# A change to a kernel

A Trainium2 kernel in raw Bass. Each change is traced through the code before it is run; then its result is given, and at the end why.

## The inputs

From the reference program:

~~~python
kernel_name = 'mk_seq_postln_d2_jaxref_r8_bf52e7'
~~~

The reference program's inputs, by name, type and shape:

~~~text
L0_attn_x: float32 [1, 2048, 128]
L0_attn_W_DKV: float32 [128, 32]
L0_attn_W_UK: float32 [32, 128]
L0_attn_W_UV: float32 [32, 128]
L0_attn_W_UQ: float32 [128, 128]
L0_attn_W_O: float32 [128, 128]
L0_ffn_weight_fp8: float32 [128, 128]
L0_ffn_bias: float32 [128]
L0_ffn_input_scale: float32 [1]
L0_ffn_weight_scale: float32 [1]
L1_attn_gamma: float32 [128]
L1_attn_beta: float32 [128]
L1_attn_W_proj: float32 [128, 128]
L1_attn_b_proj: float32 [128]
L1_attn_W_fc: float32 [128, 128]
L1_attn_b_fc: float32 [128]
L1_attn_W_bc: float32 [128, 128]
L1_attn_b_bc: float32 [128]
L1_attn_W_x1: float32 [128, 96]
L1_attn_b_x1: float32 [96]
L1_attn_W_dt1: float32 [64, 128]
L1_attn_b_dt1: float32 [128]
L1_attn_A_log1: float32 [128, 16]
L1_attn_D1: float32 [128]
L1_attn_W_x2: float32 [128, 96]
L1_attn_b_x2: float32 [96]
L1_attn_W_dt2: float32 [64, 128]
L1_attn_b_dt2: float32 [128]
L1_attn_A_log2: float32 [128, 16]
L1_attn_D2: float32 [128]
L1_ffn_Wqkv: float32 [6, 128, 3072]
L1_ffn_q_scale: float32 [6, 64]
L1_ffn_k_scale: float32 [6, 64]
L1_ffn_Wo: float32 [6, 1024, 128]
L1_ffn_ln_g: float32 [6, 128]
L1_ffn_ln_b: float32 [6, 128]
L1_ffn_W1: float32 [6, 128, 682]
L1_ffn_b1: float32 [6, 682]
L1_ffn_W2: float32 [6, 341, 128]
L1_ffn_b2: float32 [6, 128]
~~~

## The kernel

This version passes the check below. Parts that the changes do not touch are left out, as marked.

~~~python
from collections import namedtuple
from contextlib import ExitStack
import concourse.bass as bass
from concourse import mybir
ALU = mybir.AluOpType
ACT = mybir.ActivationFunctionType
AX = mybir.AxisListType
F32 = mybir.dt.float32
BF16 = mybir.dt.bfloat16
U32 = mybir.dt.uint32
P = 128
T = 2048
TILES = T // P
CH = 512
CHUNKS = T // CH
BASE = 8
def need(eng, counter, count):
    eng.wait_ge(counter, count + BASE)
# ... lines 19 to 23 left out
def start_counters(nc, counters):
    with nc.Block() as block:
        @block.sync
        def _(sp):
            for c in counters:
                sp.sem_inc(c, BASE)
# ... lines 30 to 41 left out
def ln_center(dve, s, c, k, x, mean):
    need(dve, s.ln_mean, k + 1)
    dve.tensor_tensor(c.ln_cen[:, :], x, mean, ALU.subtract).then_inc(s.ln_centered, 1)
def ln_scale(dve, s, c, k, out):
    need(dve, s.ln_sd, k + 1)
    dve.reciprocal(c.ln_rs[:, :], c.ln_sd[:, :]).then_inc(s.ln_rstd, 1)
    need(dve, s.ln_rstd, k + 1)
    dve.tensor_tensor(out, c.ln_cen[:, :], c.ln_rs[:, :], ALU.mult).then_inc(s.ln_done, 1)
# ... lines 50 to 63 left out
def load_early(sp, early):
    for dst, src in early.loads:
        sp.dma_start(dst, src).then_inc(early.loaded, 16)
class Common:
    def __init__(self, nc, ctx):
        def sb(name, shape, dt=F32):
            return ctx.enter_context(nc.sbuf_tensor(name, shape, dt))
# ... lines 71 to 73 left out
        self.ident_bf = sb("ident_bf", [P, P], BF16)
# ... lines 75 to 81 left out
        self.ps = ctx.enter_context(nc.psum_tensor("ps", [P, 8, CH], F32))
def load_phase(nc, c, x, ident):
    with ExitStack() as ctx:
# ... lines 85 to 88 left out
        def _(sp):
# ... lines 90 to 92 left out
        def _(pool):
# ... lines 94 to 99 left out
        def _(pe):
# ... lines 101 to 107 left out
        def _(dve):
            dve.wait_ge(s.ident, 16)
            dve.tensor_copy(c.ident_bf[:, :], c.ident[:, :])
# ... lines 111 to 113 left out
AHEADS = 16
AD = P // AHEADS
LATENT = 32
PAIRS = AHEADS // 2
MROWS = 8
USED = MROWS + 6 * AD
Q_PART = (0, 0, 1, 1, 0, 2)
K_PART = (0, 1, 0, 1, 2, 0)
VW = AD + 1
A_SCALE = AD ** -0.5
UNITS = [4 * (b + 1) for b in range(CHUNKS)]
STEP_UNITS = 2 * sum(UNITS)
STEPS = [(0, b) for b in range(CHUNKS)] + [(1, b) for b in reversed(range(CHUNKS))]
def units_before(st):
    return sum(UNITS[b] for _, b in STEPS[:st])
def project_phase(nc, c, m, w_dkv, w_uk, w_uv, w_uq, ones_rows, q_stack, k_stack):
    with ExitStack() as ctx:
        def sb(name, shape, dt=F32):
            return ctx.enter_context(nc.sbuf_tensor("ap_" + name, shape, dt))
        WD = sb("WD", [P, LATENT])
        WK = sb("WK", [LATENT, P])
        WV = sb("WV", [LATENT, P])
        WQ = sb("WQ", [P, P])
        CT = sb("CT", [LATENT, T])
# ... lines 138 to 141 left out
        s = Counters(nc, ctx, "ap_", "w ones zeroed filled latent ckept vdone vkept proj first rest second third stored")
        block = ctx.enter_context(nc.Block())
        @block.sync
        def _(sp):
            for dst, src in ((WD, w_dkv), (WK, w_uk), (WV, w_uv), (WQ, w_uq)):
                sp.dma_start(dst[:, :], src).then_inc(s.w, 16)
            sp.dma_start(ONES[:, :], ones_rows).then_inc(s.ones, 16)
            stacks = (q_stack, k_stack)
# ... lines 150 to 152 left out
            for i, terms in enumerate((Q_PART, K_PART)):
                sp.wait_ge(s.third, 4 * (i + 1))
                for t, part in enumerate(terms):
                    sp.dma_start(stacks[i][:, MROWS + AD * t:MROWS + AD * (t + 1), :],
# ... lines 157 to 159 left out
        def _(pool):
# ... lines 161 to 163 left out
            pool.tensor_copy(FILL[:, 1, :], ONES[:, 0:1].to_broadcast([P, T])).then_inc(s.filled, 1)
        @block.tensor
        def _(pe):
# ... lines 167 to 178 left out
                    pe.matmul(c.ps[:, 4 + k % 2, :], w[:, :], x, start=True, stop=True).then_inc(s.proj, 1)
            for t in range(TILES):
                if t >= 8:
                    pe.wait_ge(s.vkept, t // 4 - 1)
                mm = pe.matmul(c.ps[:, 6 + (t // 4) % 2, (t % 4) * P:(t % 4 + 1) * P], CT[:, t * P:(t + 1) * P], WV[:, :],
                               start=True, stop=True)
                if t % 4 == 3:
                    mm.then_inc(s.vdone, 1)
        @block.scalar
        def _(act):
            for k in range(8):
                i, b = k // 4, k % 4
                act.wait_ge(s.proj, k + 1)
                act.activation(PART[:, i, 0, CH * b:CH * (b + 1)], c.ps[:, 4 + k % 2, :], ACT.Copy).then_inc(s.first, 1)
                act.wait_ge(s.rest, k + 1)
                act.activation(PART[:, i, 1, CH * b:CH * (b + 1)], REST[:, k % 2, :], ACT.Copy).then_inc(s.second, 1)
        @block.vector
        def _(dve):
            dve.memset(m.va[:, :, :, :], 1.0).then_inc(s.zeroed, 1)
            dve.wait_ge(s.zeroed, 1)
            for b in range(CHUNKS):
                dve.wait_ge(s.latent, b + 1)
                dve.tensor_copy(CT[:, CH * b:CH * (b + 1)], c.ps[0:LATENT, b, :]).then_inc(s.ckept, 1)
            def third(k):
                i, b = k // 4, k % 4
                dve.wait_ge(s.second, k + 1)
                dve.tensor_tensor(PART[:, i, 2, CH * b:CH * (b + 1)], REST[:, k % 2, :],
                                  PART[:, i, 1, CH * b:CH * (b + 1)], ALU.subtract).then_inc(s.third, 1)
            for k in range(8):
                i, b = k // 4, k % 4
                dve.wait_ge(s.first, k + 1)
                if k >= 2:
                    dve.wait_ge(s.third, k - 1)
                dve.tensor_tensor(REST[:, k % 2, :], c.ps[:, 4 + k % 2, :], PART[:, i, 0, CH * b:CH * (b + 1)],
                                  ALU.subtract).then_inc(s.rest, 1)
                if k >= 1:
                    third(k - 1)
            third(7)
            for b in range(CHUNKS):
                dve.wait_ge(s.vdone, b + 1)
# ... lines 219 to 226 stand in the diff
            return ctx.enter_context(nc.sbuf_tensor("ac_" + name, shape, dt))
        QS = sb("QS", [P, 2, T], BF16)
        KS = sb("KS", [P, 2, T], BF16)
# ... lines 230 to 236 stand in the diff
        PT = sb("PT", [P, 4, 2, CH])
        ZERO = sb("ZERO", [P, CH])
        PICK = sb("PICK", [P, CROWS])
# ... lines 240 to 264 stand in the diff
        def _(pool):
# ... lines 266 to 323 stand in the diff
                                      start=True, stop=False, skip_group_check=True)
                for e in range(2):
                    q0 = max(0, j + e - 4 * b) * P
                    for h in range(2):
                        row = 64 * e + 32 * h
                        mm = pe.matmul(c.ps[row:row + VW, 6, q0:CH], VS[:, u, j + e, h * VW:(h + 1) * VW],
# ... lines 330 to 448 stand in the diff
    with ExitStack() as ctx:
        def sb(name, shape, dt=F32):
            return ctx.enter_context(nc.sbuf_tensor("qz_" + name, shape, dt))
        WO = sb("WO", [P, P])
        W8 = sb("W8", [P, P])
        W8T = sb("W8T", [P, P])
        BIAS = sb("BIAS", [P, 1])
        SI = sb("SI", [P, 1])
        SW = sb("SW", [P, 1])
        RSI = sb("RSI", [P, 1])
        SIW = sb("SIW", [P, 1])
        CT = sb("CT", [P, CHUNKS, CH])
        Y = sb("Y", [P, CHUNKS, CH])
        X1 = sb("X1", [P, CHUNKS, CH])
        XQ = sb("XQ", [P, CHUNKS, CH])
        UNIT = sb("UNIT", [P, CH])
        s = Counters(nc, ctx, "qz_", POST_COUNTERS)
        start_counters(nc, s)
        d = Counters(nc, ctx, "qzd_", "w")
        ln = ln_buffers(nc, ctx, c, "qz_ln_")
        one = [c.ps[:, b, :] for b in range(CHUNKS)]
        two = [c.ps[:, CHUNKS + b, :] for b in range(CHUNKS)]
        block = ctx.enter_context(nc.Block())
        def xa(b):
            return c.xa[:, 1 + CH * b:1 + CH * (b + 1)]
        @block.sync
        def _(sp):
            for dst, src in ((WO, w_o), (W8, w8), (BIAS, bias.rearrange("(p a) -> p a", a=1)),
                             (SI, in_scale.rearrange("(a b) -> a b", a=1).broadcast_to([P, 1])),
                             (SW, w_scale.rearrange("(a b) -> a b", a=1).broadcast_to([P, 1]))):
                sp.dma_start(dst[:, :], src).then_inc(d.w, 16)
        @block.tensor
        def _(pe):
            pe.wait_ge(d.w, 80)
            pe.transpose(two[0][:, 0:P], W8[:, :], c.ident[:, :]).then_inc(s.w_turned, 1)
            for b in range(CHUNKS):
                for i in range(4):
                    mm = pe.transpose(one[b][:, i * P:(i + 1) * P], m.ctx[:, 4 * b + i, :], c.ident[:, :])
                mm.then_inc(s.ct_turned, 1)
# ... lines 488 to 505 left out
        def _(act):
            for b in range(CHUNKS):
                need(act, s.ct_turned, b + 1)
                act.activation(CT[:, b, :], one[b], ACT.Copy).then_inc(s.ct_kept, 1)
            for k, var in enumerate((two, one)):
# ... lines 511 to 515 left out
        def _(dve):
            dve.wait_ge(d.w, 80)
            dve.tensor_tensor(SIW[:, :], SI[:, :], SW[:, :], ALU.mult)
            dve.reciprocal(RSI[:, :], SI[:, :]).then_inc(s.scale, 1)
            need(dve, s.scale, 1)
# ... lines 521 to 527 left out
            for b in range(CHUNKS):
# ... lines 529 to 531 left out
                dve.tensor_scalar(xq, X1[:, b, :], RSI[:, 0:1], 448.0, ALU.mult, ALU.min).then_inc(s.clipped, 1)
# ... lines 533 to 538 left out
                dve.tensor_scalar(UNIT[:, :], UNIT[:, :], 2.0 ** -6, 1.5 * 2.0 ** 20, ALU.max, ALU.mult).then_inc(s.unit, 1)
# ... lines 540 to 542 left out
                dve.tensor_tensor(xq, xq, UNIT[:, :], ALU.subtract).then_inc(s.rounded, 1)
            for b in range(CHUNKS):
                need(dve, s.o_done, b + 1)
                dve.tensor_scalar(Y[:, b, :], one[b], SIW[:, 0:1], BIAS[:, 0:1], ALU.mult, ALU.add).then_inc(s.o_kept, 1)
# ... lines 547 to 552 left out
AttentionBuffers = namedtuple("AttentionBuffers", "va ctx")
def attention_and_quant(nc, c, t, ahead=()):
    q_stack = nc.dram_tensor("q_stack", (AHEADS, USED, T), BF16, kind="Internal").ap()
    k_stack = nc.dram_tensor("k_stack", (AHEADS, USED, T), BF16, kind="Internal").ap()
    with ExitStack() as ctx:
        m = AttentionBuffers(va=ctx.enter_context(nc.sbuf_tensor("va", [P, TILES, AHEADS, VW], F32)),
                            ctx=ctx.enter_context(nc.sbuf_tensor("ctx", [P, TILES, P], F32)))
        project_phase(nc, c, m, t["L0_attn_W_DKV"], t["L0_attn_W_UK"], t["L0_attn_W_UV"], t["L0_attn_W_UQ"],
                      t["c_ones_rows"], q_stack, k_stack)
        causal_phase(nc, c, m, q_stack, k_stack, t["c_mask_qk"], t["c_mask_kq"], ahead)
# ... lines 563 to 569 left out
CROW, BROW = 80, 80
# ... lines 571 to 582 left out
def reach(eng, counter, count):
    if count > 0:
        eng.wait_ge(counter, count)
def ssm_weights(nc, ctx, loaded, t):
    def sb(name, shape, dt=F32):
        return ctx.enter_context(nc.sbuf_tensor("sm_" + name, shape, dt))
# ... lines 589 to 601 left out
    for k, (wu, bu) in enumerate((("W_fc", "b_fc"), ("W_bc", "b_bc"))):
# ... lines 603 to 607 left out
        for r, first, n in ((0, DT_RANK + STATES, STATES), (STATES, DT_RANK, BC), (48, DT_RANK, BC), (BROW, DT_RANK, STATES)):
            loads += [(WBC[:, k, r:r + n], t["W_x" + i][:, first:first + n]),
                      (BBC[r:r + n, k:k + 1], col(t["b_x" + i][first:first + n]))]
    return Early((WP, WU, WX, WBC, WDT, VEC, BX, BBC, AL, SEL), loads, loaded)
def pre_uses():
    first = ["mean1", "var1", "proj", "fc0", "fc1", "dt0", "dt1", "dl0", "dl1", "bc0", "bc1"]
    uses = [(n, 0) for n in first]
    for b in range(CHUNKS):
        at = [(MEAN1, 0, "mean1", b + 1), (VAR1, 1, "var1", b + 1), (MEAN2, 2, "mean2", b - 1), (PROJ, 3, "proj", b + 1),
              (VAR2, 4, "var2", b - 1)]
# ... lines 618 to 620 left out
        uses += [(n, k) for _, _, n, k in sorted(at) if 0 <= k < (CHUNKS if n in first else CHUNKS - 1)]
    uses += [("mean2", CHUNKS - 1), ("var2", CHUNKS - 1)]
    return {u: i for i, u in enumerate(uses)}
def ssm_phase(nc, c, x3, w):
    b_rows = nc.dram_tensor("b_rows", (CHUNKS, STATES, 2, CH), F32, kind="Internal").ap()
    with ExitStack() as ctx:
        def sb(name, shape, dt=F32):
            return ctx.enter_context(nc.sbuf_tensor("sm_" + name, shape, dt))
# ... lines 629 to 646 left out
        BCM = sb("BCM", [CROW, 2, CH], BF16)
        BCS = sb("BCS", [CROW, 2, 2, CH], BF16)
# ... lines 649 to 658 left out
        rows = (d.rows0, d.rows1, d.rows2, d.rows3)
        b_loaded = (d.bs0, d.bs1, d.bs2, d.bs3, d.bs4, d.bs5)
        left = (s.pre_left0, s.pre_left1)
        use = pre_uses()
# ... lines 663 to 671 left out
        def left_by(eng, name, b):
            reach(eng, leaves(name, b), use[name, b] // 2 + 1)
        @block.sync
        def _(sp):
            for at in range(-B_AHEAD, ALL_UNITS):
                g = at + B_AHEAD
                if g < ALL_UNITS:
                    b, i = g // UNITS_SSM, g % UNITS_SSM
                    if i == 0:
                        reach(sp, s.states, 2 * b + 2)
                        sp.dma_start(b_rows[b], BCF[BROW:BROW + STATES, :, :]).then_inc(rows[b], 16)
                        sp.wait_ge(rows[b], 16)
# ... lines 684 to 695 left out
        def _(pool):
            pool.memset(HL[:, :], 0.0).then_inc(d.zero, 1)
            def scale1(b):
                reach(pool, s.rs1, b + 1)
                pool.tensor_tensor(CEN1[:, :], CEN1[:, :], RS1[:, :], ALU.mult).then_inc(s.scaled1, 1)
            def skip(b, k):
                reach(pool, s.soft, 2 * b + 1)
                m = pool.tensor_tensor(US[:, k, :], U[:, k, :], VEC[:, 5 + 3 * k:6 + 3 * k].to_broadcast([P, CH]), ALU.mult)
# ... lines 704 to 708 left out
            def gate(b):
                reach(pool, s.sig_done, b + 1)
                pool.tensor_tensor(Z[:, b % 2, :], SG[:, :], PJ[:, :], ALU.mult).then_inc(s.gate, 1)
            def low(b):
                reach(pool, s.bc_mid, 2 * b + 2)
                pool.tensor_tensor(BCS[64:CROW, b % 2, :, :], BCR[64:CROW, :, :], BCM[64:CROW, :, :], ALU.subtract).then_inc(s.bc_done, 1)
                pool.wait_ge(s.bc_done, b + 1)
            def delta(b):
                reach(pool, s.soft, 2 * b + 2)
                pool.tensor_tensor(DX[:, b % 2, :, :], DL[:, b % 2, :, :], U[:, :, :], ALU.mult).then_inc(s.dx, 1)
            def final(b):
                reach(pool, s.rs2, b + 1)
                pool.tensor_tensor(xa(b), CEN2[:, :], RS2[:, :], ALU.mult).then_inc(s.final, 1)
            def times_b(g):
# ... lines 723 to 727 left out
                pool.tensor_tensor(DBU[:, g % 3, :], BS[:, g % B_AHEAD, :], DX[:, b % 2, i // STATES, :], ALU.mult).then_inc(s.dbu_done, 1)
# ... lines 729 to 760 left out
        def _(pe):
# ... lines 762 to 856 left out
        def _(act):
# ... lines 858 to 860 left out
            act.activation(AL[:, :, :], AL[:, :, :], ACT.Exp).then_inc(s.alog, 1)
            act.wait_ge(s.alog, 1)
            act.activation(AL[:, :, :], AL[:, :, :], ACT.Copy, scale=-1.0).then_inc(s.alog, 1)
# ... lines 864 to 872 left out
            def root1(b):
                left_by(act, "var1", b)
                act.activation(RS1[:, :], RS1[:, :], ACT.Exp, scale=-0.5).then_inc(s.rs1, 1)
            def affine(b):
                reach(act, s.scaled1, b + 1)
                act.activation(XN[:, :], CEN1[:, :], ACT.Identity, scale=VEC[:, 0:1], bias=VEC[:, 1:2]).then_inc(s.affined, 1)
# ... lines 879 to 884 left out
            def sigmoid_exp(b):
                reach(act, s.pkept, b + 1)
                act.activation(SA[:, :], SA[:, :], ACT.Exp, scale=-1.0).then_inc(s.sig_e, 1)
# ... lines 888 to 890 left out
            def sigmoid(b):
                reach(act, s.sig_s, b + 1)
                act.activation(SG[:, :], SA[:, :], ACT.Exp).then_inc(s.sig_done, 1)
# ... lines 894 to 901 left out
            def soft_exp(b, part, k):
                reach(act, s.vabs, 4 * b + 2 * part + k + 1)
                act.activation(VA[:, k, :], VA[:, k, :], ACT.Exp, scale=-1.0).then_inc(s.vexp, 1)
# ... lines 905 to 918 left out
            def middle(b, r):
                reach(act, s.bc_rest, b + 1)
                first, dst = ((32, BCS[32:48, b % 2, :, :]), (64, BCM[64:CROW, :, :]))[r]
                act.activation(dst, BCR[first:first + STATES, :, :], ACT.Copy).then_inc(s.bc_mid, 1)
# ... lines 923 to 928 left out
            def root2(b):
                left_by(act, "var2", b)
                act.activation(RS2[:, :], RS2[:, :], ACT.Exp, scale=-0.5).then_inc(s.rs2, 1)
            def decay(g):
# ... lines 933 to 937 left out
                act.activation(c.ps[:, DA_BANK[g % 3], :], DL[:, b % 2, k, :], ACT.Exp, scale=AL[:, k, n:n + 1]).then_inc(s.da_done, 1)
            def carry(g):
                reach(act, s.scanned, g + 1)
                act.activation(HL[:, g % UNITS_SSM:g % UNITS_SSM + 1], HS[:, g % 6, CH - 1:CH], ACT.Copy).then_inc(s.carried, 1)
# ... lines 942 to 1023 left out
        def _(dve):
# ... lines 1025 to 1028 left out
            def center1(b):
                filled("mean1", b)
                dve.tensor_tensor(CEN1[:, :], xa(b), pre("mean1", b), ALU.subtract).then_inc(leaves("mean1", b), 1)
# ... lines 1032 to 1037 left out
            def sigmoid_sum(b):
                reach(dve, s.sig_l, b + 1)
                dve.scalar_tensor_tensor(SA[:, :], PJ[:, :], 0.0, SA[:, :], ALU.min, ALU.subtract).then_inc(s.sig_s, 1)
            def split_rest(b):
                reach(dve, s.states, 2 * b + 2)
                dve.tensor_tensor(BCR[:, :, :], BCF[0:CROW, :, :], BCS[:, b % 2, :, :], ALU.subtract).then_inc(s.bc_rest, 1)
            def gated(b):
                reach(dve, s.y_acc, UNITS_SSM * (b + 1))
                reach(dve, s.gate, b + 1)
                dve.tensor_tensor(ACC[:, :], y_bank, Z[:, b % 2, :], ALU.mult).then_inc(s.gated, 1)
            def total(b):
                reach(dve, s.gated, b + 1)
                dve.scalar_tensor_tensor(ACC[:, :], xa(b), 2.0, ACC[:, :], ALU.mult, ALU.add).then_inc(s.total, 1)
            def center2(b):
                filled("mean2", b)
                dve.tensor_tensor(CEN2[:, :], ACC[:, :], pre("mean2", b), ALU.subtract).then_inc(leaves("mean2", b), 1)
            def scan(g):
# ... lines 1055 to 1059 left out
                dve.tensor_tensor_scan(HS[:, g % 6, :], c.ps[:, DA_BANK[g % 3], :], DBU[:, g % 3, :], HL[:, i:i + 1],
                                       ALU.mult, ALU.add).then_inc(s.scanned, 1)
            def times_c(g):
# ... lines 1063 to 1066 left out
                dve.tensor_tensor(HC[:, g % 4, :], c.ps[:, C_BANK[g % 2], :], HS[:, g % 6, :], ALU.mult).then_inc(s.hc_done, 1)
# ... lines 1068 to 1102 left out
DH = 64
INNER = HEADS * DH
# ... lines 1105 to 1109 left out
GH = HEADS // GROUPS
GD = GH * DH
VCOLS = DH + 1
# ... lines 1113 to 1120 left out
LOCAL_COUNTERS = ("tab_ready qk_done v_done squared v_kept summed roped clamped norm_log norm_a "
                  "scaled rotated kprev turned qk_kept scored maxed exped p_turned pt_kept "
                  "attended recipd o_kept o_turned ot_kept projected resid graded affined gelud gate "
                  "val gated down ffn_done gate_kept ln_mean ln_centered ln_squared ln_var "
                  "ln_eps ln_rstd normed ln_diag ln_spread")
def local_tables(nc, ctx, loaded, rope, mask, kfac):
    def sb(name, shape, dt=F32):
        return ctx.enter_context(nc.sbuf_tensor("lo_" + name, shape, dt))
# ... lines 1129 to 1132 left out
def local_phase(nc, c, wqkv, q_scale, k_scale, wo, ln_g, ln_b, w1, b1, w2, b2, tables):
    with ExitStack() as ctx:
        def sb(name, shape, dt=F32):
            return ctx.enter_context(nc.sbuf_tensor("lo_" + name, shape, dt))
# ... lines 1137 to 1142 left out
        QS = sb("QS", [P, 2, 4 * DH])
        TAB = sb("TAB", [P, 2, 4, GD])
# ... lines 1145 to 1153 left out
        RB = sb("RB", [P, 2, 2 * GD])
# ... lines 1155 to 1158 left out
        NM = sb("NM", [P, 2, GH])
# ... lines 1160 to 1180 left out
        QK_B, T_B, S_B, V_B, PT_B, O_B = (0, 1), 2, 3, 5, 6, 7
# ... lines 1182 to 1186 left out
        o_bank = c.ps[:, O_B, 0:GH * VCOLS].rearrange("p (h e) -> p h e", h=GH)
        ot_bank = c.ps[:, V_B, 0:GD]
        def chunks(eng, chunk, first):
            first()
# ... lines 1191 to 1198 left out
        def _(sp):
            def load_qs(l):
                if l > 0:
                    need(sp, s.tab_ready, TILES * (l - 1))
                for part, src in enumerate((q_scale, k_scale)):
                    row = QS[:, l % 2, :]
                    sp.dma_start(row[:, part * DH:(part + 1) * DH], src[bass.ds(l, 1), :].broadcast_to([P, DH])).then_inc(d.qs, 16)
                    for h in range(2):
                        o = (2 + part) * DH + h * (DH // 2)
                        sp.dma_start(row[:, o:o + DH // 2],
                                     src[bass.ds(l, 1), (1 - h) * (DH // 2):(2 - h) * (DH // 2)]
                                     .broadcast_to([P, DH // 2])).then_inc(d.qs, 16)
            def load_qk(l, g):
                need(sp, s.qk_done, 64 * l - 3 + g)
                src = wqkv[bass.ds(l, 1), :, 0:2 * INNER].rearrange("a p (b n) -> p (a b) n", b=2)
                sp.dma_start(W[:, g, 0:2 * GD].rearrange("p (b n) -> p b n", b=2),
                             src[:, :, GD * g:GD * (g + 1)]).then_inc(qk_slices[g], 16)
            def load_v(l, g):
                src = wqkv[bass.ds(l, 1), :, 2 * INNER + GD * g:2 * INNER + GD * (g + 1)].rearrange("a p n -> p (a n)")
                sp.dma_start(W[:, g, 2 * GD:3 * GD], src).then_inc(v_slices[g], 16)
            def load_wo(l):
                need(sp, s.projected, TILES * l)
                sp.dma_start(WO[:, :, :], wo[bass.ds(l, 1), :, :].rearrange("a (k p) n -> p (a k) n", p=P)).then_inc(d.wo, 16)
            def load_ffn(l):
                need(sp, s.ffn_done, CHUNKS * l)
                sp.dma_start(W1[:, :], w1[bass.ds(l, 1), :, :].rearrange("a p n -> (a p) n")).then_inc(d.ffn, 16)
                sp.dma_start(W2[:, 0:2, :], w2[bass.ds(l, 1), 0:256, :].rearrange("a (k p) n -> p (a k) n", p=P)).then_inc(d.ffn, 16)
                sp.dma_start(W2[0:HID - 256, 2, :], w2[bass.ds(l, 1), 256:HID, :].rearrange("a p n -> (a p) n")).then_inc(d.ffn, 16)
                for i, src in enumerate((ln_g, ln_b, b2)):
                    sp.dma_start(VEC[:, i:i + 1], src[bass.ds(l, 1), :].rearrange("a p -> p a")).then_inc(d.ffn, 16)
                for half in range(2):
                    for j, (h0, w) in enumerate(HPART):
                        sp.dma_start(B1[0:w, half, j:j + 1],
                                     b1[bass.ds(l, 1), half * HID + h0:half * HID + h0 + w].rearrange("a p -> p a")).then_inc(d.ffn, 16)
            def stage(m, l, j):
                need(sp, s.ffn_done, l * CHUNKS + j // 4 - 3)
                for rows, first in ((slice(0, 64), 1), (slice(64, P), 0)):
                    sp.dma_start(XS[rows, j % 2, :], c.xa[rows, (j % TILES) * P + first:(j % TILES) * P + first + P]).then_inc(staged[j % 2], 16)
            def shift(k, ch):
                need(sp, s.resid, k * 4 + 4)
                need(sp, s.ln_centered, k)
                for rows, first in ((slice(0, 64), 1), (slice(64, P), 0)):
                    sp.dma_start(XS2[rows, :], c.xb[rows, ch * CH + first:ch * CH + first + CH]).then_inc(d.shifted, 16)
            def window(n, j, g):
                G, par = n * 4 + g, j % 2
                need(sp, s.v_kept, G + 1)
                need(sp, s.attended, G - 7)
                sp.dma_start(VA[WIN:SPAN, par, g, :, :], VT[0:HALF, g, :, :]).then_inc(windows[g], 16)
                sp.dma_start(VB[0:SPAN, par, g, :, :], VT[WIN:P, g, :, :]).then_inc(windows[g], 16)
                need(sp, s.attended, G - 3)
                sp.dma_start(VA[0:WIN, 1 - par, g, :, :], VT[P - WIN:P, g, :, :]).then_inc(windows[g], 16)
            def layer(l, first=False, last=False):
                for j in range(TILES):
                    n = l * TILES + j
                    for g in range(GROUPS):
                        window(n, j, g)
                        if not last and j * 4 + g >= 58 and j * 4 + g < 62:
                            load_qk(l + 1, j * 4 + g - 58)
                        if not last and j == TILES - 1:
                            load_v(l + 1, g)
                        if j % 4 == 1 and g == 0 and not (first and j == 1):
                            shift(l * CHUNKS + j // 4 - 1, (j // 4 - 1) % CHUNKS)
                        if not first and j == 1 and g == 1:
                            load_wo(l)
                        if not first and j == 4 and g == 3:
                            load_ffn(l)
                        if not last and j == 8 and g == 1:
                            load_qs(l + 1)
                        if g == 3 and not (last and j >= TILES - 2):
# ... lines 1268 to 1278 left out
            for l in range(LAYERS):
                layer(l, first=l == 0, last=l == LAYERS - 1)
            shift(ALL_CHUNKS - 1, CHUNKS - 1)
        @block.gpsimd
        def _(pool):
# ... lines 1284 to 1290 left out
            def keep_prev(G, g):
                need(pool, s.scored, G - 3)
                pool.tensor_tensor(QKB[:, g, 2:4, 0:WIN], QKB[:, g, 2:4, P:KEYS],
                                   KFAC[:, :].unsqueeze(2).to_broadcast([P, 2, WIN]), ALU.mult).then_inc(s.kprev, 1)
# ... lines 1295 to 1297 left out
            def scale(G, par):
# ... lines 1299 to 1302 left out
            def table(m, k, j, part):
# ... lines 1304 to 1309 left out
                mm = pool.tensor_tensor(TAB[:, j % 2, part, :].rearrange("p (h e) -> p h e", h=GH), row, qs, ALU.mult)
# ... lines 1311 to 1345 left out
            def first():
# ... lines 1347 to 1352 left out
        def _(pe):
            pe.wait_ge(tables.loaded, 48)
            pe.wait_ge(d.vec, 1)
            def attend(G, n, par, g, slot, p, ffn):
                need(pe, s.pt_kept, G + 1)
                pe.wait_ge(windows[g], n * 48 + 48)
                if ffn is not None:
                    piece_left(p, ffn)
                for h in range(GH):
                    for b, v in enumerate((VA, VB)):
                        m = pe.matmul(c.ps[HALF * b:HALF * (b + 1), O_B, h * VCOLS:(h + 1) * VCOLS],
                                      PTS[0:SPAN, par, h * P + HALF * b:h * P + HALF * (b + 1)],
                                      v[0:SPAN, slot, g, h, :], start=True, stop=True, skip_group_check=True)
                m.then_inc(s.attended, 1)
# ... lines 1367 to 1493 left out
            def first():
# ... lines 1495 to 1501 left out
        def _(act):
# ... lines 1503 to 1572 left out
            def first():
# ... lines 1574 to 1580 left out
        def _(dve):
# ... lines 1582 to 1598 left out
            def rope_sin(G, n, par, slot):
# ... lines 1600 to 1602 left out
                src = c.ps[:, QK_B[par], :].rearrange("p (x a e) -> p x a e", a=2, e=DH // 2)[:, :, ::-1, :]
                dst = RB[:, par, :].rearrange("p (x a e) -> p x a e", a=2, e=DH // 2)
# ... lines 1605 to 1614 left out
            def maxes(G, par):
                need(dve, s.scored, G + 1)
                need(dve, s.exped, G - 1)
                dve.tensor_reduce(NM[:, par, :].rearrange("p (i h) -> p h i", h=2),
                                  s_bank.rearrange("p h (i e) -> p h i e", i=2), AX.X, ALU.max,
                                  negate=True).then_inc(s.maxed, 1)
# ... lines 1621 to 1681 left out
            def first():
# ... lines 1683 to 1687 left out
def store_phase(nc, c, x3, out):
    with ExitStack() as ctx:
# ... lines 1690 to 1699 left out
        def _(pe):
# ... lines 1701 to 1712 left out
        def _(act):
# ... lines 1714 to 1718 left out
        def _(dve):
# ... lines 1720 to 1732 left out
        def _(sp):
# ... lines 1734 to 1751 left out
def constants():
# ... lines 1753 to 1755 left out
    half = np.arange(0, DH, 2, dtype=f32)
# ... lines 1757 to 1761 left out
    scale = base[None, :] ** power[:, None]
    both = lambda a: np.concatenate([a, a], -1)
# ... lines 1764 to 1796 left out
~~~

## The check

Each version is built for the chip and then run in the instruction-level simulator with its race detector on. The run must end, and the outputs must be finite and agree with the reference within bounds. A version can fail by a data race, a semaphore race, a deadlock, NaN or inf, wrong values, a read of memory that it has not written, or a refusal by the build. The simulator fills memory that was never written with NaN and refuses most reads of bytes that still belong to an earlier tile.

## Change 1, to the kernel above

~~~diff
--- before.py
+++ after.py
@@ -219,8 +219,34 @@
                 dve.tensor_copy(m.va[:, 4 * b:4 * b + 4, :, 0:AD],
                                 c.ps[:, 6 + b % 2, :].rearrange("p (t h e) -> p t h e", t=4, e=AD)).then_inc(s.vkept, 1)
 CROWS = 32 + VW
+ALL_STEPS = [(p, b) for p in range(PAIRS) for b in (range(CHUNKS) if p % 2 == 0 else reversed(range(CHUNKS)))]
+FIRST_UNIT = [sum(UNITS[b] for _, b in ALL_STEPS[:st]) for st in range(len(ALL_STEPS) + 1)]
+ROOM = (4, 5, 7)
 CAUSAL_COUNTERS = ("vs_ready p1_scored p1_maxed m_neg m_a m_b m_c m_d m_turned m_kept s_done exped attended "
                    "ctx_left ctx_turned ctx_sum ctx_done")
+def after(eng, counter, count):
+    if count > 0:
+        eng.wait_ge(counter, count)
+ALL_UNITS_AC = FIRST_UNIT[-1]
+STEP_OF = [st for st, (_, b) in enumerate(ALL_STEPS) for _ in range(UNITS[b])]
+PACE = ((0, 4), (1, 12), (8, 24), (20, 40), (36, 56), (236, 256), (292, 308), (304, 316), (312, 320), (320, 320))
+def searched(n):
+    for (n0, a0), (n1, a1) in zip(PACE, PACE[1:]):
+        if n <= n1:
+            return a0 + -(-(a1 - a0) * (n - n0) // (n1 - n0))
+def turned_at(st):
+    ready = min(n for n in range(ALL_UNITS_AC + 1) if searched(n) >= FIRST_UNIT[st + 1])
+    return min(ready + 1, FIRST_UNIT[st] - 1)
+TURN_AT = [turned_at(st) for st in range(len(ALL_STEPS))]
+CONTEXT_AT = [FIRST_UNIT[st + 1] + 2 for st in range(len(ALL_STEPS))]
+def room_uses():
+    uses = [("p1", k) for k in range(2 * searched(0))] + [("max", 0)]
+    for n in range(ALL_UNITS_AC):
+        uses += [("p1", k) for k in range(2 * searched(n), 2 * searched(n + 1))]
+        uses += [("ctx", st) for st in range(len(ALL_STEPS)) if CONTEXT_AT[st] == n]
+        uses += [("max", st) for st in range(len(ALL_STEPS)) if TURN_AT[st] == n]
+    uses += [("ctx", len(ALL_STEPS) - 1)]
+    return {u: (ROOM[k % 3], uses[k - 3] if k >= 3 else None) for k, u in enumerate(uses)}
 def causal_phase(nc, c, m, q_stack, k_stack, mask_qk, mask_kq, ahead):
     with ExitStack() as ctx:
         def sb(name, shape, dt=F32):
@@ -230,7 +256,7 @@
         VS = sb("VS", [P, 2, TILES, 2 * VW])
         MQK = sb("MQK", [P, P], BF16)
         MKQ = sb("MKQ", [P, P], BF16)
-        PM = sb("PM", [P, CHUNKS, 4, 2])
+        PM = sb("PM", [P, 2, CHUNKS, 4, 2])
         NM = sb("NM", [P, 4, 2])
         NR = sb("NR", [P, 4, 2])
         M3 = sb("M3", [P, 4, P], BF16)
@@ -240,25 +266,25 @@
         CX = sb("CX", [P, CH])
         LI = sb("LI", [P, 4, 2])
         s = Counters(nc, ctx, "ac_", CAUSAL_COUNTERS)
-        start_counters(nc, s)
         d = Counters(nc, ctx, "acd_", "stack0 stack1 masks zero")
         stack = (d.stack0, d.stack1)
-        m_bank = c.ps[:, 7, :].bitcast(BF16)
-        o_bank = c.ps[:, 7, CH // 2:CH // 2 + 4 * CROWS]
         m3 = M3[:, :, :].rearrange("p t (s r) -> p t s r", s=2)
+        room = room_uses()
+        STEPS = range(len(ALL_STEPS))
         block = ctx.enter_context(nc.Block())
+        def bank(kind, k):
+            return c.ps[:, room[kind, k][0], :]
         @block.sync
         def _(sp):
             sp.dma_start(MQK[:, :], mask_qk).then_inc(d.masks, 16)
             sp.dma_start(MKQ[:, :], mask_kq).then_inc(d.masks, 16)
-            with sp.Fori(0, PAIRS // 2) as it:
-                for u in range(2):
-                    need(sp, s.ctx_done, it * len(STEPS) + CHUNKS * (u - 1))
-                    for dst, src in ((QS, q_stack), (KS, k_stack)):
-                        for h in range(2):
-                            sp.dma_start(dst[64 * h:64 * h + USED, u, :],
-                                         src[bass.ds(it * 4 + 2 * u + h, 1), :, :].rearrange("h r t -> (h r) t"))\
-                              .then_inc(stack[u], 16)
+            for p in range(PAIRS):
+                u = p % 2
+                after(sp, s.ctx_done, CHUNKS * (p - 1))
+                for dst, src in ((QS, q_stack), (KS, k_stack)):
+                    for h in range(2):
+                        sp.dma_start(dst[64 * h:64 * h + USED, u, :],
+                                     src[2 * p + h:2 * p + h + 1, :, :].rearrange("h r t -> (h r) t")).then_inc(stack[u], 16)
             for early in ahead:
                 load_early(sp, early)
         @block.gpsimd
@@ -266,58 +292,95 @@
             pool.memset(ZERO[:, :], 0.0)
             pool.tensor_tensor(PICK[:, :], c.ident[:, 0:CROWS], c.ident[:, 64:64 + CROWS], ALU.add)
             pool.memset(M3[:, :, :], 0.0).then_inc(d.zero, 1)
-            with pool.Fori(0, PAIRS // 2) as it:
-                for u in range(2):
-                    need(pool, s.ctx_done, it * len(STEPS) + CHUNKS * (u - 1))
-                    pool.tensor_copy(VS[:, u, :, :], m.va[:, :, :, :].rearrange("p t h e -> p t (h e)")
-                                     [:, :, bass.ds((it * 2 + u) * (2 * VW), 2 * VW)]).then_inc(s.vs_ready, 1)
+            def values(p):
+                after(pool, s.ctx_done, CHUNKS * (p - 1))
+                pool.tensor_copy(VS[:, p % 2, :, :], m.va[:, :, 2 * p:2 * p + 2, :].rearrange("p t h e -> p t (h e)"))\
+                    .then_inc(s.vs_ready, 1)
+            def maxima(st):
+                pool.wait_ge(s.m_neg, st + 1)
+                after(pool, s.m_turned, st)
+                pool.tensor_copy(m3[:, :, :, 0], NM[:, :, :]).then_inc(s.m_a, 1)
+                pool.wait_ge(s.m_a, st + 1)
+                pool.tensor_tensor(NR[:, :, :], NM[:, :, :], m3[:, :, :, 0], ALU.subtract).then_inc(s.m_b, 1)
+                pool.wait_ge(s.m_b, st + 1)
+                pool.tensor_copy(m3[:, :, :, 1], NR[:, :, :]).then_inc(s.m_c, 1)
+                pool.wait_ge(s.m_c, st + 1)
+                pool.tensor_tensor(m3[:, :, :, 2], NR[:, :, :], m3[:, :, :, 1], ALU.subtract).then_inc(s.m_d, 1)
+            values(0)
+            for st in STEPS:
+                maxima(st)
+                if st % CHUNKS == 1 and st // CHUNKS + 1 < PAIRS:
+                    values(st // CHUNKS + 1)
         @block.tensor
         def _(pe):
             pe.wait_ge(d.masks, 32)
             pe.wait_ge(d.zero, 1)
-            def p1(it, st, n, h):
-                u, b = STEPS[st]
+            def vacated(kind, k):
+                before = room[kind, k][1]
+                if before is not None and before[0] == "p1":
+                    pe.wait_ge(s.p1_maxed, before[1] + 1)
+                if before is not None and before[0] == "max":
+                    pe.wait_ge(s.m_kept, before[1] + 1)
+                if before is not None and before[0] == "ctx":
+                    pe.wait_ge(s.ctx_done, before[1] + 1)
+            def p1(st, n):
+                p, b = ALL_STEPS[st]
+                u = p % 2
                 i, j = n // (b + 1), n % (b + 1)
                 last = j == b
                 w = (i + 1) * P if last else CH
                 q0 = CH * b + P * i
-                if n == 0 and h == 0 and st % CHUNKS == 0:
-                    pe.wait_ge(stack[u], it * 64 + 64)
-                need(pe, s.p1_maxed, 2 * (it * STEP_UNITS + units_before(st) + n) + h - 1)
-                mm = pe.matmul(c.ps[:, 4 + h, 0:w], QS[64 * h:64 * h + USED, u, q0:q0 + P],
-                               KS[64 * h:64 * h + USED, u, CH * j:CH * j + w], start=True, stop=not last)
+                k = 2 * (FIRST_UNIT[st] + n)
+                if n == 0 and st % CHUNKS == 0:
+                    pe.wait_ge(stack[u], (p // 2) * 64 + 64)
+                for h in range(2):
+                    vacated("p1", k + h)
+                    mm = pe.matmul(bank("p1", k + h)[:, 0:w], QS[64 * h:64 * h + USED, u, q0:q0 + P],
+                                   KS[64 * h:64 * h + USED, u, CH * j:CH * j + w], start=True, stop=not last)
+                    if not last:
+                        mm.then_inc(s.p1_scored, 1)
                 if last:
-                    mm = pe.matmul(c.ps[:, 4 + h, w - P:w], c.ident_bf[:, :], MQK[:, :], start=False, stop=True)
-                mm.then_inc(s.p1_scored, 1)
-            def maxima(it, st):
-                need(pe, s.m_d, it * len(STEPS) + st + 1)
-                need(pe, s.m_kept, it * len(STEPS) + st)
+                    for half in range(2):
+                        for h in range(2):
+                            rows = slice(64 * ((h + half) % 2), 64 * ((h + half) % 2) + 64)
+                            mm = pe.matmul(bank("p1", k + h)[:, w - P:w], c.ident_bf[rows, :], MQK[rows, :],
+                                           start=False, stop=half == 1)
+                            if half == 1:
+                                mm.then_inc(s.p1_scored, 1)
+            def maxima(st):
+                pe.wait_ge(s.m_d, st + 1)
+                vacated("max", st)
+                m_bank = bank("max", st).bitcast(BF16)
                 for i in range(4):
                     mm = pe.transpose(m_bank[:, i * P:(i + 1) * P], M3[:, i, :], c.ident_bf[:, :])
                 mm.then_inc(s.m_turned, 1)
-            def s2(it, st, j):
-                u, b = STEPS[st]
-                n = units_before(st) + j
+            def s2(st, j):
+                p, b = ALL_STEPS[st]
+                u = p % 2
+                n = FIRST_UNIT[st] + j
                 q0 = max(0, j - 4 * b) * P
-                need(pe, s.exped, it * STEP_UNITS + n - 1)
+                after(pe, s.exped, n - 1)
                 if j == 0:
-                    need(pe, s.m_kept, it * len(STEPS) + st + 1)
+                    pe.wait_ge(s.m_kept, st + 1)
                 for h in range(2):
                     mm = pe.matmul(c.ps[:, 2 * (n % 2) + h, q0:CH], KS[64 * h:64 * h + USED, u, P * j:P * (j + 1)],
                                    QS[64 * h:64 * h + USED, u, CH * b + q0:CH * (b + 1)], start=True, stop=j < 4 * b)
                 if j >= 4 * b:
-                    for h in range(2):
-                        mm = pe.matmul(c.ps[:, 2 * (n % 2) + h, q0:q0 + P], c.ident_bf[:, :], MKQ[:, :],
-                                       start=False, stop=True)
+                    for half in range(2):
+                        for h in range(2):
+                            rows = slice(64 * ((h + half) % 2), 64 * ((h + half) % 2) + 64)
+                            mm = pe.matmul(c.ps[:, 2 * (n % 2) + h, q0:q0 + P], c.ident_bf[rows, :], MKQ[rows, :],
+                                           start=False, stop=half == 1)
                 mm.then_inc(s.s_done, 1)
-            def attend(it, st, j):
-                u, b = STEPS[st]
-                n = units_before(st) + j
-                need(pe, s.exped, it * STEP_UNITS + n + 2)
+            def attend(st, j):
+                p, b = ALL_STEPS[st]
+                u = p % 2
+                n = FIRST_UNIT[st] + j
+                pe.wait_ge(s.exped, n + 2)
                 if j == 0:
-                    need(pe, s.ctx_left, it * len(STEPS) + st)
+                    after(pe, s.ctx_left, st)
                     if st % CHUNKS == 0:
-                        need(pe, s.vs_ready, it * 2 + u + 1)
+                        pe.wait_ge(s.vs_ready, p + 1)
                     if b == 0:
                         for h in range(2):
                             pe.matmul(c.ps[64 + 32 * h:64 + 32 * h + VW, 6, :], ZERO[:, 0:VW], ZERO[:, :],
@@ -330,119 +393,107 @@
                                        PT[:, (n + e) % 4, h, q0:CH], start=(j == 0 and q0 == 0),
                                        stop=j == UNITS[b] - 2, skip_group_check=True)
                 mm.then_inc(s.attended, 1)
-            def turn_context(it, st):
-                k = it * len(STEPS) + st
-                need(pe, s.ctx_left, k + 1)
-                need(pe, s.ctx_done, k)
+            def turn_context(st):
+                pe.wait_ge(s.ctx_left, st + 1)
+                vacated("ctx", st)
+                o_bank = bank("ctx", st)
                 for i in range(4):
                     mm = pe.matmul(o_bank[:, i * CROWS:(i + 1) * CROWS], CX[:, i * P:(i + 1) * P],
                                    PICK[:, :], start=i == 0, stop=True, skip_group_check=True)
                 mm.then_inc(s.ctx_turned, 1)
             pe.matmul(c.ps[:, 6, :], ZERO[:, 0:P], ZERO[:, :], start=True, stop=True)
-            with pe.Fori(0, PAIRS // 2) as it:
-                for n in range(UNITS[0]):
-                    for h in range(2):
-                        p1(it, 0, n, h)
-                maxima(it, 0)
-                for st, (u, b) in enumerate(STEPS):
-                    after = UNITS[STEPS[st + 1][1]] if st + 1 < len(STEPS) else 0
-                    among = max(2, UNITS[b] - 3)
-                    for n in range(UNITS[b] + 1):
-                        search = [(i, h) for i in range(after) if i * among // after == n for h in range(2)]
-                        cuts = [len(search) * i // 3 for i in range(4)]
-                        for i, h in search[cuts[0]:cuts[1]]:
-                            p1(it, st + 1, i, h)
-                        if n < UNITS[b]:
-                            s2(it, st, n)
-                        for i, h in search[cuts[1]:cuts[2]]:
-                            p1(it, st + 1, i, h)
-                        if n >= 2 and n % 2 == 0:
-                            attend(it, st, n - 2)
-                        for i, h in search[cuts[2]:cuts[3]]:
-                            p1(it, st + 1, i, h)
-                        if n == among:
-                            if st >= 1:
-                                turn_context(it, st - 1)
-                            if after:
-                                maxima(it, st + 1)
-                turn_context(it, len(STEPS) - 1)
+            def search(first, last):
+                for n in range(first, last):
+                    p1(STEP_OF[n], n - FIRST_UNIT[STEP_OF[n]])
+            search(0, searched(0))
+            maxima(0)
+            for n in range(ALL_UNITS_AC):
+                st = STEP_OF[n]
+                p0, p2 = searched(n), searched(n + 1)
+                p1_ = (p0 + p2) // 2
+                search(p0, p1_)
+                s2(st, n - FIRST_UNIT[st])
+                search(p1_, p2)
+                if n in CONTEXT_AT:
+                    turn_context(CONTEXT_AT.index(n))
+                if n >= 2 and n % 2 == 0:
+                    before = STEP_OF[n - 2]
+                    attend(before, n - 2 - FIRST_UNIT[before])
+                if n in TURN_AT:
+                    maxima(TURN_AT.index(n))
+            attend(STEP_OF[-1], UNITS[ALL_STEPS[-1][1]] - 2)
+            turn_context(len(STEPS) - 1)
         @block.scalar
         def _(act):
             act.wait_ge(d.zero, 1)
-            def leave(it, st):
-                k = it * len(STEPS) + st
-                need(act, s.attended, it * (STEP_UNITS // 2) + units_before(st + 1) // 2)
-                need(act, s.ctx_turned, k)
+            def leave(st):
+                act.wait_ge(s.attended, FIRST_UNIT[st + 1] // 2)
+                after(act, s.ctx_turned, st)
                 act.activation(CX[:, :], c.ps[:, 6, :], ACT.Copy).then_inc(s.ctx_left, 1)
-            with act.Fori(0, PAIRS // 2) as it:
-                for st, (u, b) in enumerate(STEPS):
-                    for j in range(UNITS[b]):
-                        n = units_before(st) + j
-                        q0 = max(0, j - 4 * b) * P
-                        need(act, s.s_done, it * STEP_UNITS + n + 1)
-                        need(act, s.attended, it * (STEP_UNITS // 2) + (n // 2 - 1))
-                        act.activation(PT[:, n % 4, :, q0:CH], c.ps[:, 2 * (n % 2):2 * (n % 2) + 2, q0:CH], ACT.Exp,
-                                       scale=A_SCALE).then_inc(s.exped, 1)
-                        if j == 0 and st >= 1:
-                            leave(it, st - 1)
-                leave(it, len(STEPS) - 1)
+            def keep_maxima(st):
+                p, b = ALL_STEPS[st]
+                m_bank = bank("max", st).bitcast(BF16)
+                act.wait_ge(s.m_turned, st + 1)
+                for h in range(2):
+                    mm = act.activation(QS[64 * h:64 * h + 3, p % 2, CH * b:CH * (b + 1)], m_bank[64 * h:64 * h + 3, 0:CH], ACT.Copy)
+                mm.then_inc(s.m_kept, 1)
+            keep_maxima(0)
+            for n in range(ALL_UNITS_AC):
+                st = STEP_OF[n]
+                j = n - FIRST_UNIT[st]
+                q0 = max(0, j - 4 * ALL_STEPS[st][1]) * P
+                act.wait_ge(s.s_done, n + 1)
+                after(act, s.attended, n // 2 - 1)
+                act.activation(PT[:, n % 4, :, q0:CH], c.ps[:, 2 * (n % 2):2 * (n % 2) + 2, q0:CH], ACT.Exp,
+                               scale=A_SCALE).then_inc(s.exped, 1)
+                if j == 0 and st >= 1:
+                    leave(st - 1)
+                if n in TURN_AT:
+                    keep_maxima(TURN_AT.index(n))
+            leave(len(STEPS) - 1)
         @block.vector
         def _(dve):
             dve.wait_ge(d.zero, 1)
-            def p1_max(it, st, n):
-                u, b = STEPS[st]
+            def p1_max(st, n):
+                b = ALL_STEPS[st][1]
                 i, j = n // (b + 1), n % (b + 1)
                 w = (i + 1) * P if j == b else CH
-                done = 2 * (it * STEP_UNITS + units_before(st) + n)
                 for h in range(2):
-                    need(dve, s.p1_scored, done + h + 1)
-                    dve.tensor_reduce(PM[:, j, i, h:h + 1], c.ps[:, 4 + h, 0:w], AX.X, ALU.max).then_inc(s.p1_maxed, 1)
-            def maxima(it, st):
-                u, b = STEPS[st]
-                k = it * len(STEPS) + st
-                need(dve, s.p1_maxed, 2 * (it * STEP_UNITS + units_before(st + 1)))
-                dve.tensor_reduce(NM[:, :, :], PM[:, 0:b + 1, :, :].rearrange("p j i s -> p i s j"), AX.X, ALU.max,
-                                  negate=True).then_inc(s.m_neg, 1)
-                need(dve, s.m_neg, k + 1)
-                need(dve, s.m_turned, k)
-                dve.tensor_copy(m3[:, :, :, 0], NM[:, :, :]).then_inc(s.m_a, 1)
-                need(dve, s.m_a, k + 1)
-                dve.tensor_tensor(NR[:, :, :], NM[:, :, :], m3[:, :, :, 0], ALU.subtract).then_inc(s.m_b, 1)
-                need(dve, s.m_b, k + 1)
-                dve.tensor_copy(m3[:, :, :, 1], NR[:, :, :]).then_inc(s.m_c, 1)
-                need(dve, s.m_c, k + 1)
-                dve.tensor_tensor(m3[:, :, :, 2], NR[:, :, :], m3[:, :, :, 1], ALU.subtract).then_inc(s.m_d, 1)
-            def keep_maxima(it, st):
-                u, b = STEPS[st]
-                need(dve, s.m_turned, it * len(STEPS) + st + 1)
+                    k = 2 * (FIRST_UNIT[st] + n) + h
+                    dve.wait_ge(s.p1_scored, k + 1)
+                    dve.tensor_reduce(PM[:, st % 2, j, i, h:h + 1], bank("p1", k)[:, 0:w], AX.X, ALU.max,
+                                      negate=True).then_inc(s.p1_maxed, 1)
+                    if n == 0 and h == 0 and st >= 2:
+                        lowest(st - 1)
+            def lowest(st):
+                b = ALL_STEPS[st][1]
+                dve.wait_ge(s.p1_maxed, 2 * FIRST_UNIT[st + 1])
+                after(dve, s.m_d, st)
+                dve.tensor_reduce(NM[:, :, :], PM[:, st % 2, 0:b + 1, :, :].rearrange("p j i s -> p i s j"), AX.X,
+                                  ALU.min).then_inc(s.m_neg, 1)
+            def context(st):
+                p, b = ALL_STEPS[st]
+                o = bank("ctx", st)[:, 0:4 * CROWS].rearrange("p (i r) -> p i r", r=CROWS)
+                dve.wait_ge(s.ctx_turned, st + 1)
+                dve.reciprocal(LI[:, :, :], o[:, :, AD::32]).then_inc(s.ctx_sum, 1)
+                dve.wait_ge(s.ctx_sum, st + 1)
                 for h in range(2):
-                    mm = dve.tensor_copy(QS[64 * h:64 * h + 3, u, CH * b:CH * (b + 1)], m_bank[64 * h:64 * h + 3, 0:CH])
-                mm.then_inc(s.m_kept, 1)
-            def context(it, st):
-                u, b = STEPS[st]
-                k = it * len(STEPS) + st
-                o = o_bank.rearrange("p (i r) -> p i r", r=CROWS)
-                need(dve, s.ctx_turned, k + 1)
-                dve.reciprocal(LI[:, :, :], o[:, :, AD::32]).then_inc(s.ctx_sum, 1)
-                need(dve, s.ctx_sum, k + 1)
-                for h in range(2):
-                    mm = dve.tensor_tensor(m.ctx[:, 4 * b:4 * b + 4, bass.ds((it * 2 + u) * (2 * AD) + h * AD, AD)],
+                    first = p * 2 * AD + h * AD
+                    mm = dve.tensor_tensor(m.ctx[:, 4 * b:4 * b + 4, first:first + AD],
                                            o[:, :, 32 * h:32 * h + AD], LI[:, :, h:h + 1].to_broadcast([P, 4, AD]), ALU.mult)
                 mm.then_inc(s.ctx_done, 1)
-            with dve.Fori(0, PAIRS // 2) as it:
-                for n in range(UNITS[0]):
-                    p1_max(it, 0, n)
-                maxima(it, 0)
-                keep_maxima(it, 0)
-                for st in range(len(STEPS)):
-                    if st + 1 < len(STEPS):
-                        for n in range(UNITS[STEPS[st + 1][1]]):
-                            p1_max(it, st + 1, n)
-                        maxima(it, st + 1)
-                        keep_maxima(it, st + 1)
-                    if st >= 1:
-                        context(it, st - 1)
-                context(it, len(STEPS) - 1)
+            def search(first, last):
+                for n in range(first, last):
+                    p1_max(STEP_OF[n], n - FIRST_UNIT[STEP_OF[n]])
+            search(0, searched(0))
+            lowest(0)
+            for n in range(ALL_UNITS_AC):
+                search(searched(n), searched(n + 1))
+                if searched(n) < ALL_UNITS_AC == searched(n + 1):
+                    lowest(STEPS[-1])
+                if n in CONTEXT_AT:
+                    context(CONTEXT_AT.index(n))
+            context(len(STEPS) - 1)
 POST_COUNTERS = ("ct_turned ct_kept y_done summed scale clipped low bits unit magic rounded w_turned w_kept o_done "
                  "o_kept o_summed " + LN_NAMES)
 def quant_phase(nc, c, m, w_o, w8, bias, in_scale, w_scale):
~~~

### Trace

1. The hunks in order.
 - Module level: `ALL_STEPS`, `FIRST_UNIT`, `PACE`, `searched`, `TURN_AT`, `CONTEXT_AT`, `room_uses` and `after` are new.
 - `PM` gains a slot axis of 2. `start_counters` leaves this phase. `m_bank` and `o_bank` give way to `bank(kind, k)` over PSUM banks 4, 5 and 7.
 - sync: an unrolled load of QS/KS by pair.
 - gpsimd: unrolled VS copies, and the split of NM into M3 moves here from vector.
 - tensor: `vacated`, masks in two 64-row halves, one 320-unit loop.
 - scalar: takes `keep_maxima`.
 - vector: negated maxima, `lowest`, `context`.

2. Schedule numbers. UNITS is 4, 8, 12, 16, so a pair has 40 units and the total is 320. `FIRST_UNIT` starts 0, 4, 12, 24, 40, 56, 68, 76, 80 and ends 240, 244, 252, 264, 280, 296, 308, 316, 320. `searched(0)` = 4, `searched(1)` = 12, `searched(8)` = 24, `searched(20)` = 40, and from n = 311 it is 320. It covers n = 320.

3. Are the turns unique, as `.index(n)` needs? `TURN_AT` is -1, 2, 9, 21, 37, 49, 57, 61, 65, 73, 85 and so on. The tail is 225, 233, 245, 262, 279, 292, 304, 312. All differ, and step 0 is handled before the loop. `CONTEXT_AT` is 6, 14, 26, 42, ..., 318, 322, where 322 is the call after the loop. The `uses` list holds searches, then ctx, then max in each n, and the tensor code issues in that order.

4. Counters without BASE. Every `need` in the phase becomes `wait_ge` or `after`, which skips counts of 0. project_phase uses `Counters` with plain waits in the same way. No stale offset is left.

5. Can tensor `maxima(st)` wait for a `lowest(st)` that vector reaches only after a later search? `lowest(st-1)` sits after the h = 0 reduce of the next step's unit 0. So unit `FIRST_UNIT[st+1]` must be issued by the end of n = TURN_AT[st].
 - st = 1: n = 2, `searched(3)` = 16 > 12.
 - st = 2: n = 9, `searched(10)` = 27 > 24.
 - st = 27: n = 262, `searched(263)` = 282 > 280.
 - st = 28: n = 279, `searched(280)` = 256 + ceil(52·44/56) = 297 > 296.
 - st = 29: 309 > 308. st = 30: `searched(305)` = 317 > 316.
 - st = 31: `lowest(STEPS[-1])` fires at n = 310, before 312.
 Each one is in time, the tightest by one unit.

6. gpsimd order. `values(p)` stands between maxima(4(p-1)+1) and the next, and waits `ctx_done` >= 4(p-1). For p = 3 that is 8, which context(7) gives at n = 82; tensor needs maxima(10) at n = 85. For p = 5: 162 against 165. For p = 7: 242 against 245. Vector's `after(dve, s.m_d, st)` in lowest(10) needs only maxima(9), which precedes values(3). lowest(11) comes at n = 100, later than 82. No cycle forms there.

7. scalar order. After exp(n), `keep_maxima` waits for the turn at tensor's end of iteration n. That turn follows s2(n) and attend(n-2), so neither waits on it. Tensor's first search past it may wait `m_kept`, and scalar needs only s2(n), which is already issued. At n = FIRST_UNIT[st], `leave(st-1)` waits `attended` = n/2, given by attend(n-2) in the same iteration, whose wait `exped` >= n is already met. `turn_context(st-1)` at n + 2 then finds `ctx_left`. The last attend is unit 318, making `attended` 160 = 320/2, which the final leave wants.

8. Room reuse. Each use waits for the use three earlier: `p1_maxed`, `m_kept` or `ctx_done`, each at index + 1. max(0) follows eight p1 uses and waits `p1_maxed` >= 6. Could a last-block pair stall with bank h = 0 half done? `vacated("p1", k+1)` refers to a use before k, so vector does not need k for it. The PSUM page's bank collision rule between engines is met, because a reader's bank is rewritten only after its counter.

9. Mask halves. The sequence by (row tile, bank) is (0,A), (64,B), (0,A), (64,B), (64,A), (0,B). Could two row tiles write one bank together, which the Trainium skill's PSUM page says collides? (64,A) shares its tile with the mask (64,B) before it, so it follows that one's stream. Mask (0,A) has the same 128 columns and started earlier, and the TensorE page states matmuls start and end in program order. (0,B) starts after (64,A), hence after (64,B). Instructions next to each other never pair different tiles with one bank. This is an argument from timing, not a semaphore, so some risk stays. Values: the two halves of the identity sum to the full mask, `start=False` on bits that the main matmul has set, and `p1_scored` counts h = 0 then h = 1.

10. QS/KS/VS. Slot u is reloaded after `ctx_done` >= 4(p-1), when every step of pair p-2 has finished through context. The stack count is 4·16 = 64 per load, and the pair-2 DMAs cannot be issued before pair 0 is consumed, so `stack0` >= 64 is unambiguous. Unit 80 is searched at n = 60, with its load released at 42. keep_maxima writes QS columns of b only after `m_turned`, which follows `m_d`, `m_neg` and all p1 reads of those columns; s2 waits `m_kept`.

11. The maxima chain. PM holds -max and `ALU.min` over j gives -max overall, the old value. PM slot st%2 is rewritten a full step after lowest(st-2) read it, on the same queue. `lowest` waits `p1_maxed` = 2·FIRST_UNIT[st+1], so its reads of PM are fenced. NM is rewritten after `m_d` >= st; M3 after `m_turned` >= st. gpsimd touches only SBUF here (NM, NR, M3), and each dependent op waits on m_a, m_b or m_c. NR's rewrite follows `m_neg`, which follows the previous `m_d`.

12. LI. Formerly `turn_context` waited for the previous `ctx_done`. At the end the uses are ctx29, max31, ctx30, ctx31, so ctx31 waits only for ctx29. Then reciprocal(31) may follow the products that read LI with no semaphore between. This is a write after read on vector alone; the PSUM page calls that queue strict FIFO, and the VectorE page's warning concerns read after write. `ctx_sum` fences the read after write. A detector stricter than queue order could object; nothing printed suggests one.

13. Operands. `o[:, :, AD::32]` takes columns 8 and 40 of 41. The context products have one PSUM input. Scalar reads bf16 PSUM and writes SBUF, which is legal. PM grows by 128 bytes per partition. PT: exp(n) waits `attended` n//2-1, covering unit n-4; s2(n) waits `exped` n-1.

14. Weighing. No wait lacks its increment, no bank is taken early, and the values are unchanged. The riskiest new accesses are the swapped mask halves, closed by the shared row tile and in-order matmuls, and the LI rewrite, closed by the vector queue's order. The forecast is a pass, with a data race as the leading alternative.

Verdict before the run: it passes the check (chance of passing: 82 in 100).

### Result

The version failed with a data race.

~~~text
PsumBankConflict: PSUM bank conflict (core 0): PE WRITE(ps) and the earlier PE WRITE(ps) both use PSUM bank 4, partitions 0-31, and nothing orders them: the earlier instruction is PE instruction #48 and engine PE is only synchronized with PE instructions through #44. PSUM collision: two Tensor Engine matmuls from different row tiles (stationary operands at SBUF partitions 0 and 64, tiling mode 64x128) write the same PSUM bank quadrant (partitions 0-127 and 0-127) without ordering. The PE array runs different row tiles of one tiling mode concurrently; on trn2 this is NRT error 1004 (PSUM_COLLISION) at 4 or more fp32 columns per matmul and silently wrong sums at 1-2 columns.
Prior Instruction I-721 :  PE Matmult out=[dt.float32@ps_set+2048:[[4096, 128], [1, 128]]] in=[dt.bfloat16@ac_MQK_set:[[128, 64], [1, 128]], dt.bfloat16@ident_bf_set:[[128, 64], [1, 128]]] start_tensor_calc=False stop_tensor_calc=False tile_size=(64, 128) tile_position=(0, 0) 
Current Instruction I-723 :  PE Matmult out=[dt.float32@ps_set+2048:[[4096, 128], [1, 128]]] in=[dt.bfloat16@ac_MQK_set+8192:[[128, 64], [1, 128]], dt.bfloat16@ident_bf_set+8192:[[128, 64], [1, 128]]] start_tensor_calc=False stop_tensor_calc=True tile_size=(64, 128) tile_position=(64, 0)  update:S[ac_p1_scored]++1
~~~

## Trying a fix

Both instructions write bank 4, partitions 0-127, on PE. I-721, PE instruction #48, is the mask half for h = 0 with rows 0-63; I-723 is its second half with rows 64-127, reached because `(h + half) % 2` swaps the halves. Between them comes only the h = 1 half in another bank. No wait lies there, and PE is synchronized only through #44. Step 9 saw this pair but took queue order as enough; row tiles 0 and 64 of one tiling mode run concurrently. The split into `rows` set this off, and `s2` repeats it for `MKQ`. A repair must keep two unordered row tiles of one tiling mode out of one bank. One 128-row mask matmul per bank does so; a semaphore between the halves would need a new counter and a PE wait.

~~~diff
--- before.py
+++ after.py
@@ -341,11 +341,8 @@
                         mm.then_inc(s.p1_scored, 1)
                 if last:
-                    for half in range(2):
-                        for h in range(2):
-                            rows = slice(64 * ((h + half) % 2), 64 * ((h + half) % 2) + 64)
-                            mm = pe.matmul(bank("p1", k + h)[:, w - P:w], c.ident_bf[rows, :], MQK[rows, :],
-                                           start=False, stop=half == 1)
-                            if half == 1:
-                                mm.then_inc(s.p1_scored, 1)
+                    for h in range(2):
+                        mm = pe.matmul(bank("p1", k + h)[:, w - P:w], c.ident_bf[:, :], MQK[:, :],
+                                       start=False, stop=True)
+                        mm.then_inc(s.p1_scored, 1)
             def maxima(st):
                 pe.wait_ge(s.m_d, st + 1)
@@ -367,9 +364,7 @@
                                    QS[64 * h:64 * h + USED, u, CH * b + q0:CH * (b + 1)], start=True, stop=j < 4 * b)
                 if j >= 4 * b:
-                    for half in range(2):
-                        for h in range(2):
-                            rows = slice(64 * ((h + half) % 2), 64 * ((h + half) % 2) + 64)
-                            mm = pe.matmul(c.ps[:, 2 * (n % 2) + h, q0:q0 + P], c.ident_bf[rows, :], MKQ[rows, :],
-                                           start=False, stop=half == 1)
+                    for h in range(2):
+                        mm = pe.matmul(c.ps[:, 2 * (n % 2) + h, q0:q0 + P], c.ident_bf[:, :], MKQ[:, :],
+                                       start=False, stop=True)
                 mm.then_inc(s.s_done, 1)
             def attend(st, j):
~~~

Each bank now gets a 64-row score matmul and then one 128-row mask matmul. The passing kernel's `s2` used exactly this order. `p1_scored` still rises once per head, h = 0 first, and the mask sums are unchanged, so no count or space total moves. The remaining risk is a fault that the early stop hid, chiefly the rewrite of `LI` in the last `context`, which rests on vector queue order alone. A pass is more likely than not. Chance of passing: 82 in 100.

The patched version failed with a data race.

~~~text
RaceCondition: Single-core race (core 0)
WRITE(ac_LI) without proper synchronization with prior op READ(ac_LI) which is DVE instruction #791, but this WRITE is only synchronized with DVE instructions through #790.
Prior Instruction I-7420 : DVE TensorTensor wait:S[ac_ctx_sum]>=30 out=[dt.float32@ctx_set+1136:[[2048, 128], [128, 4], [1, 8]]] in=[dt.float32@ps_set+2560:[[4096, 128], [41, 4], [1, 8]], dt.float32@ac_LI_set:[[8, 128], [2, 4], [0, 8]]] op=AluOpType.mult 
Current Instruction I-7423 : DVE Reciprocal wait:S[ac_ctx_turned]>=31 out=[dt.float32@ac_LI_set:[[8, 128], [1, 8]]] in=[dt.float32@ps_set+2056:[[4096, 128], [41, 4], [32, 2]]]  update:S[ac_ctx_sum]++1
~~~

### A second try, on top of the first

The first try's cause held: the bank conflict is gone, and a fault it hid shows. I-7423, the reciprocal of `context(30)`, writes `LI`, which DVE instruction #791, the h = 0 product of `context(29)`, reads. DVE is synchronized only through #790. The wait `ctx_turned` >= 31 does not help, since the last uses are ctx29, max31, ctx30, ctx31, and `vacated` looks three uses back, so PE turns context 30 without `ctx_done` of 29; context 31 likewise skips 30. The change set this off by dropping `need(pe, s.ctx_done, k)` from `turn_context`. Step 12 saw this rewrite and let it rest on queue order. While `LI` has one slot, a repair must have the previous products complete before the reciprocal. Waiting in `context` covers every step and leaves PE free.

~~~diff
--- before.py
+++ after.py
@@ -470,4 +470,5 @@
                 p, b = ALL_STEPS[st]
                 o = bank("ctx", st)[:, 0:4 * CROWS].rearrange("p (i r) -> p i r", r=CROWS)
+                after(dve, s.ctx_done, st)
                 dve.wait_ge(s.ctx_turned, st + 1)
                 dve.reciprocal(LI[:, :, :], o[:, :, AD::32]).then_inc(s.ctx_sum, 1)
~~~

`ctx_done` reaches st when the last product of `context(st - 1)` completes, and both products come earlier in the same queue, so the wait orders the rewrite and cannot deadlock. `PM` needs no such wait: `p1_maxed` counts that PE awaits come after `lowest(st - 2)`. `NM` waits `m_d`. The reported access lies near the end of the phase, so little of it remains unseen; wrong values or a fault in the final steps are the residual risk. Chance of passing: 88 in 100.

The patched version passed the check.

The run confirms that the two patches together satisfy the check over the whole kernel; the patched version was not run on a chip. Both faults are cured: each bank's mask is no longer split between two 64-row tiles, and `LI` is rewritten after its last reads. The `s2` mask edit was never run alone. What is given up is the change's split of the mask into 64-row halves.

## Why change 1 failed

By the Trainium skill's PSUM page, software must synchronize different row tiles that write one bank. The old mask matmul, `c.ident_bf[:, :]`, used all 128 rows, hence no 64-row tile. For `LI` the checker's rule decides: vector queue order alone does not order a write after a read. The skill measures overlapping row-tile writes as error 1004, but no run on a chip shows whether the two mask halves overlap, so harm there is unclear; for `LI` only the check has shown a fault.

The trace in hindsight. Step 9 went wrong. It raised the exact pair, then closed it with "Instructions next to each other never pair different tiles with one bank." Adjacency is not the rule. The TensorE page has different row tiles running concurrently with starts about 4 ns apart; start and completion order does not keep two writing spans apart. The printed loop has no wait between half 0 and half 1, which shows it before the run. The step itself said "not a semaphore", yet closed.

Step 12 also found a real objection and closed it on queue order. It named only the final reciprocal, but the second run stopped one context earlier, at `context(30)`: that use follows a `p1` use of its bank, whose `p1_maxed` says nothing of the products of `context(29)`. The step said that "nothing printed suggests" a stricter detector; the second run shows one. Step 14 repeats both closures. The pace and turn numbers of steps 2 and 5 recount correctly.

To carry over. When matmuls use row tiles, list for every PSUM bank and 32-partition quadrant the row tile of each write; two different row tiles of one tiling mode there need an explicit order that has the earlier write complete, or separate banks or quadrants, and in the check a matmul standing between them does not order them. When a wait is dropped, look for every other buffer whose rewrite it ordered, also on a single queue.
